# A change to a kernel

A Trainium2 kernel in Tile for eight cores. Each change is traced through the code before it is run; then its result is given, and at the end why.

## The inputs

From the reference program:

~~~python
kernel_name = 'mk_flamingo_gated_d1_seqx_r8_7691e2'
~~~

The reference program's inputs, by name, type and shape, before any split over the cores:

~~~text
x: bfloat16 [8, 56, 128]
ctx_1024: bfloat16 [8, 1500, 128]
g_xattn: bfloat16 [1]
g_ffn: bfloat16 [1]
L0_xattn_w_q: bfloat16 [128, 128]
L0_xattn_w_k: bfloat16 [128, 128]
L0_xattn_w_v: bfloat16 [128, 128]
L0_xattn_w_o: bfloat16 [128, 128]
L0_ffn_gate_w: bfloat16 [8, 128]
L0_ffn_gate_up_w: bfloat16 [8, 1024, 128]
L0_ffn_down_w: bfloat16 [8, 128, 512]
~~~

## The kernel

This version passes the check below.

~~~python
import math
import ml_dtypes
import numpy as np
from concourse import mybir
BF = mybir.dt.bfloat16
F32 = mybir.dt.float32
ACTF = mybir.ActivationFunctionType
ALU = mybir.AluOpType
T, S, D, H, HD = 56, 1500, 128, 16, 8
E, F = 8, 512
KT, KS = 12, 125
EPS = 1e-5
def input_shard_spec():
    sh = ("core_a", "core_b", "hbm")
    return {"x": (sh, None, None), "ctx_1024": (sh, None, None)}
def kernel(tc, ins, outs):
    nc = tc.nc
    x_in, ctx_in = ins["x"], ins["ctx_1024"]
    out = outs[0]
    j = np.arange(128)
    mask8 = ((j[:, None] // 8) % 8 == np.arange(8)[None, :]).astype(np.float32)
    mask4 = ((j[:, None] // 8) % 4 == np.arange(4)[None, :]).astype(np.float32)
    constf = nc.inline_tensor(np.concatenate([mask8, mask4, np.eye(128, dtype=np.float32)], axis=1), name="constf")
    constb = nc.inline_tensor(np.eye(128, dtype=np.float32).astype(ml_dtypes.bfloat16), name="constb")
    with (
        tc.sbuf_pool(name="sb", bufs=1) as sb,
        tc.sbuf_pool(name="wk", bufs=4) as wk,
        tc.psum_pool(name="ps", bufs=3) as ps,
        tc.psum_pool(name="pa", bufs=1) as pa,
    ):
        x_t = sb.tile([T, D], BF, name="x_t")
        nc.scalar.dma_start(out=x_t[:], in_=x_in[0])
        wq_t = sb.tile([128, 128], BF, name="wq_t")
        nc.scalar.dma_start(out=wq_t[:], in_=ins["L0_xattn_w_q"][:, :])
        idb = sb.tile([128, 128], BF, name="idb")
        nc.gpsimd.dma_start(out=idb[:], in_=constb[:])
        cf = sb.tile([128, 140], F32, name="cf")
        nc.gpsimd.dma_start(out=cf[:], in_=constf[:])
        wk_t = sb.tile([128, 128], BF, name="wk_t")
        nc.scalar.dma_start(out=wk_t[:], in_=ins["L0_xattn_w_k"][:, :])
        wv_t = sb.tile([128, 128], BF, name="wv_t")
        nc.gpsimd.dma_start(out=wv_t[:], in_=ins["L0_xattn_w_v"][:, :])
        wo_t = sb.tile([128, 128], BF, name="wo_t")
        nc.gpsimd.dma_start(out=wo_t[:], in_=ins["L0_xattn_w_o"][:, :])
        gw_t = sb.tile([E, 128], BF, name="gw_t")
        nc.gpsimd.dma_start(out=gw_t[:], in_=ins["L0_ffn_gate_w"][:, :])
        g_t = sb.tile([T, 2], BF, name="g_t")
        nc.gpsimd.dma_start(out=g_t[:, 0:1], in_=ins["g_xattn"][:].partition_broadcast(T))
        nc.gpsimd.dma_start(out=g_t[:, 1:2], in_=ins["g_ffn"][:].partition_broadcast(T))
        ctxT = sb.tile([128, 1536], BF, name="ctxT")
        ctxT2 = sb.tile([128, 16], BF, name="ctxT2")
        nc.sync.dma_start_transpose(out=ctxT[:, 0:1488], in_=ctx_in[0, 0:1488, :])
        nc.sync.dma_start_transpose(out=ctxT2[:, :], in_=ctx_in[0, 1484:1500, :])
        guT = sb.tile([128, E * 2 * F], BF, name="guT")
        gu_flat = ins["L0_ffn_gate_up_w"][:, :, :].rearrange("e f h -> (e f) h")
        for i in range(4):
            nc.sync.dma_start_transpose(out=guT[:, i * 2048:(i + 1) * 2048], in_=gu_flat[i * 2048:(i + 1) * 2048, :])
        dnT = sb.tile([128, 4, E * 128], BF, name="dnT")
        dn_flat = ins["L0_ffn_down_w"][:, :, :].rearrange("e h f -> (e h) f")
        for i in range(2):
            nc.sync.dma_start_transpose(out=dnT[:, :, i * 512:(i + 1) * 512], in_=dn_flat[i * 512:(i + 1) * 512, :])
        m8 = cf[:, 0:8]
        m4 = cf[:, 8:12]
        idf = cf[:, 12:140]
        ones = sb.tile([128, 128], BF, name="ones")
        nc.gpsimd.memset(ones[:], 1.0)
        eps_t = sb.tile([T, 1], F32, name="eps_t")
        nc.gpsimd.memset(eps_t[:], -0.5)
        tg = sb.tile([T, 2], F32, name="tg")
        nc.scalar.activation(tg[:], g_t[:], ACTF.Tanh)
        def layernorm(dst, src, nm):
            st = wk.tile([T, 6], F32, name="st" + nm)
            mv = wk.tile([T, 2], F32, name="mv" + nm)
            ve = wk.tile([T, 1], F32, name="ve" + nm)
            rs = wk.tile([T, 1], F32, name="rs" + nm)
            nc.vector.bn_stats(out=st[:], in_=src)
            nc.vector.bn_aggr(out=mv[:], in_=st[:])
            nc.vector.tensor_scalar_add(out=ve[:], in0=mv[:, 1:2], scalar1=EPS)
            nc.gpsimd.tensor_tensor(out=rs[:], in0=ve[:], in1=eps_t[:], op=ALU.pow)
            nc.vector.tensor_scalar(out=dst, in0=src, scalar1=mv[:, 0:1], scalar2=rs[:], op0=ALU.subtract, op1=ALU.mult)
        def transpose_in(w, rows, name):
            p = ps.tile([128, 128], BF, tag="s", name="tp" + name)
            nc.tensor.transpose(p[:, 0:rows], w, idb[0:rows, 0:rows])
            o = sb.tile([128, rows], BF, name="o" + name)
            nc.vector.tensor_copy(o[:], p[:, 0:rows])
            return o
        wqT = transpose_in(wq_t[:], 128, "wqT")
        wkT = transpose_in(wk_t[:], 128, "wkT")
        xn = sb.tile([T, D], BF, name="xn")
        layernorm(xn[:], x_t[:], "1")
        xnT = transpose_in(xn[:], T, "xnT")
        q_ps = ps.tile([128, 2, 512], F32, tag="s", name="q_ps")
        nc.tensor.matmul(q_ps[:, 0, 0:T], lhsT=wqT[:], rhs=xnT[:], start=True, stop=True)
        qbd = sb.tile([128, 8, T], BF, name="qbd")
        nc.vector.scalar_tensor_tensor(
            out=qbd[:], in0=q_ps[:, 0:1, 0:T].broadcast_to([128, 8, T]), scalar=1.0 / math.sqrt(HD),
            in1=m8.unsqueeze(2).broadcast_to([128, 8, T]), op0=ALU.mult, op1=ALU.mult)
        wvT = transpose_in(wv_t[:], 128, "wvT")
        nc.vector.tensor_copy(ctxT[:, 1488:1500], ctxT2[:, 4:16])
        kT = sb.tile([128, 1536], BF, name="kT")
        vv = sb.tile([128, KT, 128], BF, name="vv")
        for c in range(3):
            kp = ps.tile([128, 2, 512], F32, tag="s", name="kp")
            nc.tensor.matmul(kp[:, 0, 0:500], lhsT=wkT[:], rhs=ctxT[:, c * 500:(c + 1) * 500], start=True, stop=True)
            nc.vector.tensor_copy(kT[:, c * 500:(c + 1) * 500], kp[:, 0, 0:500])
            vp = ps.tile([128, 2, 512], F32, tag="s", name="vp")
            for i in range(4):
                k = c * 4 + i
                nc.tensor.matmul(vp[0:KS, 0, i * 128:(i + 1) * 128], lhsT=ctxT[:, k * KS:(k + 1) * KS], rhs=wvT[:], start=True, stop=True)
            nc.vector.tensor_copy(vv[0:KS, c * 4:(c + 1) * 4, :], vp[0:KS, 0, :].rearrange("p (a b) -> p a b", a=4))
        acc = pa.tile([128, 512], F32, name="acc")
        qb = qbd[:].rearrange("p a b -> p (a b)")
        def scores(k):
            s = ps.tile([128, 2, 512], F32, tag="s", name="s")
            for r in range(2):
                nc.tensor.matmul(s[0:KS, r, 0:448], lhsT=kT[64 * r:64 * r + 64, k * KS:(k + 1) * KS], rhs=qb[64 * r:64 * r + 64, :], start=True, stop=True)
            return s
        def expo(s):
            p = wk.tile([128, 2, 448], BF, tag="p", name="p")
            nc.scalar.activation(p[0:KS], s[0:KS, :, 0:448], ACTF.Exp)
            return p
        def attnv(k, p):
            pf = p[:].rearrange("p a b -> p (a b)")
            for w in range(2):
                for g in range(4):
                    lhs = vv[0:KS, k, 32 * g:32 * g + 32] if w == 0 else ones[0:KS, 0:32]
                    nc.tensor.matmul(acc[32 * g:32 * g + 32, w * 224:(w + 1) * 224], lhsT=lhs, rhs=pf[0:KS, 224 * g:224 * (g + 1)],
                                     start=(k == 0 and w == 0), stop=(k == KT - 1), skip_group_check=True, tile_position=(0, 32 * g))
        for k in range(KT):
            attnv(k, expo(scores(k)))
        woT = transpose_in(wo_t[:], 128, "woT")
        gwT_p = ps.tile([128, 128], BF, tag="s", name="gwT_p")
        nc.tensor.transpose(gwT_p[:, 0:E], gw_t[:], idb[0:E, 0:E])
        gwT = sb.tile([128, E], F32, name="gwT")
        nc.vector.tensor_copy(gwT[:], gwT_p[:, 0:E])
        rinv = sb.tile([128, 224], F32, name="rinv")
        nc.vector.reciprocal(rinv[:], acc[:, 224:448])
        om = sb.tile([128, 4, T], F32, name="om")
        nc.vector.tensor_tensor(out=om[:], in0=acc[:, 0:224].rearrange("p (a b) -> p a b", a=4), in1=m4.unsqueeze(2).broadcast_to([128, 4, T]), op=ALU.mult)
        on = sb.tile([128, 4, T], BF, name="on")
        nc.vector.tensor_tensor(out=on[:], in0=om[:], in1=rinv[:].rearrange("p (a b) -> p a b", a=4), op=ALU.mult)
        wo_ps = pa.tile([128, 512], F32, tag="acc", name="wo_ps")
        for hh in range(4):
            nc.tensor.matmul(wo_ps[0:T, 0:128], lhsT=on[:, hh, :], rhs=woT[:], start=(hh == 0), stop=(hh == 3))
        x1 = sb.tile([T, D], F32, name="x1")
        nc.vector.scalar_tensor_tensor(out=x1[:], in0=wo_ps[0:T, 0:128], scalar=tg[:, 0:1], in1=x_t[:], op0=ALU.mult, op1=ALU.add)
        xn2 = sb.tile([T, D], F32, name="xn2")
        layernorm(xn2[:], x1[:], "2")
        t2 = ps.tile([128, 128], F32, tag="s", name="t2")
        nc.tensor.transpose(t2[:, 0:T], xn2[:], idf[0:T, 0:T])
        x2b = sb.tile([128, T], BF, name="x2b")
        nc.vector.tensor_copy(x2b[:], t2[:, 0:T])
        x2f = sb.tile([128, T], F32, name="x2f")
        nc.scalar.copy(x2f[:], t2[:, 0:T])
        lg = pa.tile([128, 512], F32, tag="misc", name="lg")
        nc.tensor.matmul(lg[0:T, 0:E], lhsT=x2f[:], rhs=gwT[:], start=True, stop=True)
        lgs = sb.tile([T, E], F32, name="lgs")
        nc.vector.tensor_copy(lgs[:], lg[0:T, 0:E])
        mx = sb.tile([T, 8], F32, name="mx")
        nc.vector.max(out=mx[:], in_=lgs[:])
        dl = sb.tile([T, 1], F32, name="dl")
        nc.vector.tensor_tensor(out=dl[:], in0=mx[:, 0:1], in1=mx[:, 1:2], op=ALU.subtract)
        th = sb.tile([T, 1], F32, name="th")
        nc.scalar.activation(th[:], dl[:], ACTF.Tanh, scale=0.5)
        w1 = sb.tile([T, 1], F32, name="w1")
        nc.vector.tensor_scalar(out=w1[:], in0=th[:], scalar1=0.5, scalar2=0.5, op0=ALU.mult, op1=ALU.add)
        w2 = sb.tile([T, 1], F32, name="w2")
        nc.vector.tensor_scalar(out=w2[:], in0=th[:], scalar1=-0.5, scalar2=0.5, op0=ALU.mult, op1=ALU.add)
        c2 = sb.tile([T, E], F32, name="c2")
        nc.vector.tensor_scalar(out=c2[:], in0=lgs[:], scalar1=mx[:, 1:2], scalar2=w2[:], op0=ALU.is_equal, op1=ALU.mult)
        c1 = sb.tile([T, E], F32, name="c1")
        nc.vector.tensor_scalar(out=c1[:], in0=lgs[:], scalar1=mx[:, 0:1], scalar2=w1[:], op0=ALU.is_equal, op1=ALU.mult)
        cc = sb.tile([T, E], F32, name="cc")
        nc.vector.tensor_tensor(out=cc[:], in0=c1[:], in1=c2[:], op=ALU.add)
        dg = sb.tile([T, E, T], BF, name="dg")
        nc.vector.tensor_tensor(out=dg[:], in0=cc[:].unsqueeze(2).broadcast_to([T, E, T]),
                                in1=idf[0:T, 0:T].unsqueeze(1).broadcast_to([T, E, T]), op=ALU.mult)
        cb = pa.tile([128, 512], F32, tag="misc", name="cb")
        nc.tensor.matmul(cb[:, 0:448], lhsT=ones[0:T, :], rhs=dg[:].rearrange("p a b -> p (a b)"), start=True, stop=True)
        xs = sb.tile([128, E, T], BF, name="xs")
        nc.vector.tensor_tensor(out=xs[:], in0=cb[:, 0:448].rearrange("p (a b) -> p a b", a=E),
                                in1=x2b[:].unsqueeze(1).broadcast_to([128, E, T]), op=ALU.mult)
        y_ps = pa.tile([128, 512], F32, tag="acc", name="y_ps")
        for ep in range(4):
            gp = ps.tile([128, 2, 512], F32, tag="s", name="gp")
            for half in range(2):
                for ei in range(2):
                    e = ep * 2 + ei
                    for fc in range(4):
                        col = e * 1024 + half * 512 + fc * 128
                        dst = gp[:, half, (ei * 4 + fc) * T:(ei * 4 + fc + 1) * T]
                        rhs = x2b[:] if half == 0 else xs[:, e, :]
                        nc.tensor.matmul(dst, lhsT=guT[:, col:col + 128], rhs=rhs, start=True, stop=True)
            gl = wk.tile([128, 448], F32, tag="gl", name="gl")
            nc.scalar.activation(gl[:], gp[:, 0, 0:448], ACTF.Gelu)
            h = wk.tile([128, 8, T], BF, tag="h", name="h")
            nc.vector.tensor_tensor(out=h[:].rearrange("p a b -> p (a b)"), in0=gp[:, 1, 0:448], in1=gl[:], op=ALU.mult)
            for ei in range(2):
                e = ep * 2 + ei
                for fc in range(4):
                    nc.tensor.matmul(y_ps[0:T, 0:128], lhsT=h[:, ei * 4 + fc, :], rhs=dnT[:, fc, e * 128:(e + 1) * 128],
                                     start=(ep == 0 and ei == 0 and fc == 0), stop=(ep == 3 and ei == 1 and fc == 3))
        yo = sb.tile([T, D], BF, name="yo")
        nc.vector.scalar_tensor_tensor(out=yo[:], in0=y_ps[0:T, 0:128], scalar=tg[:, 1:2], in1=x1[:], op0=ALU.mult, op1=ALU.add)
        every = sb.tile([T, 8, D], BF, name="every")
        with tc.collective(replica_groups=[list(range(8))], shared_outs=[every[:]], sems=1) as cc_:
            (recv,) = cc_.sems
            inc = cc_.remote_dma_broadcast_einops(every[:], yo[:], remote_sem=recv, repeat="R p f -> S p R f")
            cc_.wait_inc(recv, inc, acquire=[every[:]])
        nc.sync.dma_start(out=out[:, :, :].rearrange("r p f -> p r f"), in_=every[:])
~~~

## The check

Each version is built for the chip and then run in the instruction-level simulator with its race detector on. The run must end, and the outputs must be finite and agree with the reference within bounds. A version can fail by a data race, a semaphore race, a deadlock, NaN or inf, wrong values, a read of memory that it has not written, or a refusal by the build. The simulator fills memory that was never written with NaN and refuses most reads of bytes that still belong to an earlier tile. Tile gives a tile its slot at its first write; tiles of one tag take their slots in the order in which the code first writes them, while other ready work may be reordered; a deadlock over slots is found when the kernel is built.

## Change 1, to the kernel above

~~~diff
--- before.py
+++ after.py
@@ -1,15 +1,18 @@
 import math
-import ml_dtypes
-import numpy as np
 from concourse import mybir
 BF = mybir.dt.bfloat16
 F32 = mybir.dt.float32
 ACTF = mybir.ActivationFunctionType
 ALU = mybir.AluOpType
+ENG = mybir.EngineType
 T, S, D, H, HD = 56, 1500, 128, 16, 8
 E, F = 8, 512
-KT, KS = 12, 125
+TP = 64
+KS = 128
+KT = 12
+ROWS = [min(KS, S - k * KS) for k in range(KT)]
 EPS = 1e-5
+BANK = 2048
 def input_shard_spec():
     sh = ("core_a", "core_b", "hbm")
     return {"x": (sh, None, None), "ctx_1024": (sh, None, None)}
@@ -17,194 +20,335 @@
     nc = tc.nc
     x_in, ctx_in = ins["x"], ins["ctx_1024"]
     out = outs[0]
-    j = np.arange(128)
-    mask8 = ((j[:, None] // 8) % 8 == np.arange(8)[None, :]).astype(np.float32)
-    mask4 = ((j[:, None] // 8) % 4 == np.arange(4)[None, :]).astype(np.float32)
-    constf = nc.inline_tensor(np.concatenate([mask8, mask4, np.eye(128, dtype=np.float32)], axis=1), name="constf")
-    constb = nc.inline_tensor(np.eye(128, dtype=np.float32).astype(ml_dtypes.bfloat16), name="constb")
+    pe, ve, ac, gp = nc.tensor, nc.vector, nc.scalar, nc.gpsimd
     with (
         tc.sbuf_pool(name="sb", bufs=1) as sb,
-        tc.sbuf_pool(name="wk", bufs=4) as wk,
-        tc.psum_pool(name="ps", bufs=3) as ps,
-        tc.psum_pool(name="pa", bufs=1) as pa,
+        tc.psum_pool(name="ps", bufs=1) as ps,
     ):
-        x_t = sb.tile([T, D], BF, name="x_t")
-        nc.scalar.dma_start(out=x_t[:], in_=x_in[0])
-        wq_t = sb.tile([128, 128], BF, name="wq_t")
-        nc.scalar.dma_start(out=wq_t[:], in_=ins["L0_xattn_w_q"][:, :])
-        idb = sb.tile([128, 128], BF, name="idb")
-        nc.gpsimd.dma_start(out=idb[:], in_=constb[:])
-        cf = sb.tile([128, 140], F32, name="cf")
-        nc.gpsimd.dma_start(out=cf[:], in_=constf[:])
-        wk_t = sb.tile([128, 128], BF, name="wk_t")
-        nc.scalar.dma_start(out=wk_t[:], in_=ins["L0_xattn_w_k"][:, :])
-        wv_t = sb.tile([128, 128], BF, name="wv_t")
-        nc.gpsimd.dma_start(out=wv_t[:], in_=ins["L0_xattn_w_v"][:, :])
-        wo_t = sb.tile([128, 128], BF, name="wo_t")
-        nc.gpsimd.dma_start(out=wo_t[:], in_=ins["L0_xattn_w_o"][:, :])
-        gw_t = sb.tile([E, 128], BF, name="gw_t")
-        nc.gpsimd.dma_start(out=gw_t[:], in_=ins["L0_ffn_gate_w"][:, :])
-        g_t = sb.tile([T, 2], BF, name="g_t")
-        nc.gpsimd.dma_start(out=g_t[:, 0:1], in_=ins["g_xattn"][:].partition_broadcast(T))
-        nc.gpsimd.dma_start(out=g_t[:, 1:2], in_=ins["g_ffn"][:].partition_broadcast(T))
-        ctxT = sb.tile([128, 1536], BF, name="ctxT")
-        ctxT2 = sb.tile([128, 16], BF, name="ctxT2")
-        nc.sync.dma_start_transpose(out=ctxT[:, 0:1488], in_=ctx_in[0, 0:1488, :])
-        nc.sync.dma_start_transpose(out=ctxT2[:, :], in_=ctx_in[0, 1484:1500, :])
-        guT = sb.tile([128, E * 2 * F], BF, name="guT")
-        gu_flat = ins["L0_ffn_gate_up_w"][:, :, :].rearrange("e f h -> (e f) h")
-        for i in range(4):
-            nc.sync.dma_start_transpose(out=guT[:, i * 2048:(i + 1) * 2048], in_=gu_flat[i * 2048:(i + 1) * 2048, :])
-        dnT = sb.tile([128, 4, E * 128], BF, name="dnT")
-        dn_flat = ins["L0_ffn_down_w"][:, :, :].rearrange("e h f -> (e h) f")
-        for i in range(2):
-            nc.sync.dma_start_transpose(out=dnT[:, :, i * 512:(i + 1) * 512], in_=dn_flat[i * 512:(i + 1) * 512, :])
-        m8 = cf[:, 0:8]
-        m4 = cf[:, 8:12]
-        idf = cf[:, 12:140]
-        ones = sb.tile([128, 128], BF, name="ones")
-        nc.gpsimd.memset(ones[:], 1.0)
-        eps_t = sb.tile([T, 1], F32, name="eps_t")
-        nc.gpsimd.memset(eps_t[:], -0.5)
-        tg = sb.tile([T, 2], F32, name="tg")
-        nc.scalar.activation(tg[:], g_t[:], ACTF.Tanh)
-        def layernorm(dst, src, nm):
-            st = wk.tile([T, 6], F32, name="st" + nm)
-            mv = wk.tile([T, 2], F32, name="mv" + nm)
-            ve = wk.tile([T, 1], F32, name="ve" + nm)
-            rs = wk.tile([T, 1], F32, name="rs" + nm)
-            nc.vector.bn_stats(out=st[:], in_=src)
-            nc.vector.bn_aggr(out=mv[:], in_=st[:])
-            nc.vector.tensor_scalar_add(out=ve[:], in0=mv[:, 1:2], scalar1=EPS)
-            nc.gpsimd.tensor_tensor(out=rs[:], in0=ve[:], in1=eps_t[:], op=ALU.pow)
-            nc.vector.tensor_scalar(out=dst, in0=src, scalar1=mv[:, 0:1], scalar2=rs[:], op0=ALU.subtract, op1=ALU.mult)
-        def transpose_in(w, rows, name):
-            p = ps.tile([128, 128], BF, tag="s", name="tp" + name)
-            nc.tensor.transpose(p[:, 0:rows], w, idb[0:rows, 0:rows])
-            o = sb.tile([128, rows], BF, name="o" + name)
-            nc.vector.tensor_copy(o[:], p[:, 0:rows])
-            return o
-        wqT = transpose_in(wq_t[:], 128, "wqT")
-        wkT = transpose_in(wk_t[:], 128, "wkT")
-        xn = sb.tile([T, D], BF, name="xn")
-        layernorm(xn[:], x_t[:], "1")
-        xnT = transpose_in(xn[:], T, "xnT")
-        q_ps = ps.tile([128, 2, 512], F32, tag="s", name="q_ps")
-        nc.tensor.matmul(q_ps[:, 0, 0:T], lhsT=wqT[:], rhs=xnT[:], start=True, stop=True)
-        qbd = sb.tile([128, 8, T], BF, name="qbd")
-        nc.vector.scalar_tensor_tensor(
-            out=qbd[:], in0=q_ps[:, 0:1, 0:T].broadcast_to([128, 8, T]), scalar=1.0 / math.sqrt(HD),
-            in1=m8.unsqueeze(2).broadcast_to([128, 8, T]), op0=ALU.mult, op1=ALU.mult)
-        wvT = transpose_in(wv_t[:], 128, "wvT")
-        nc.vector.tensor_copy(ctxT[:, 1488:1500], ctxT2[:, 4:16])
-        kT = sb.tile([128, 1536], BF, name="kT")
-        vv = sb.tile([128, KT, 128], BF, name="vv")
-        for c in range(3):
-            kp = ps.tile([128, 2, 512], F32, tag="s", name="kp")
-            nc.tensor.matmul(kp[:, 0, 0:500], lhsT=wkT[:], rhs=ctxT[:, c * 500:(c + 1) * 500], start=True, stop=True)
-            nc.vector.tensor_copy(kT[:, c * 500:(c + 1) * 500], kp[:, 0, 0:500])
-            vp = ps.tile([128, 2, 512], F32, tag="s", name="vp")
-            for i in range(4):
-                k = c * 4 + i
-                nc.tensor.matmul(vp[0:KS, 0, i * 128:(i + 1) * 128], lhsT=ctxT[:, k * KS:(k + 1) * KS], rhs=wvT[:], start=True, stop=True)
-            nc.vector.tensor_copy(vv[0:KS, c * 4:(c + 1) * 4, :], vp[0:KS, 0, :].rearrange("p (a b) -> p a b", a=4))
-        acc = pa.tile([128, 512], F32, name="acc")
-        qb = qbd[:].rearrange("p a b -> p (a b)")
-        def scores(k):
-            s = ps.tile([128, 2, 512], F32, tag="s", name="s")
+        def bank(name, b, n=1, dt=F32):
+            per = 512 if dt == F32 else 1024
+            shape = [128, per] if n == 1 else [128, n, per]
+            return ps.tile(shape, dt, name=name, offset=b * BANK)
+        def sbt(shape, dt, name):
+            return sb.tile(shape, dt, name=name)
+        with tc.manual_schedule(engines={ENG.PE, ENG.Activation, ENG.DVE, ENG.Pool, ENG.SP}):
+            ac.preload_act_table_set("natural_log_exp_and_others")
+            x_t = sbt([T, D], BF, "x_t")
+            nc.sync.dma_start(out=x_t[:], in_=x_in[0])
+            ctxT = sbt([128, 1536], BF, "ctxT")
+            nc.sync.dma_start_transpose(out=ctxT[:, 0:512], in_=ctx_in[0, 0:512, :])
+            nc.sync.dma_start_transpose(out=ctxT[:, 512:1488], in_=ctx_in[0, 512:1488, :])
+            ctxT2 = sbt([128, 16], BF, "ctxT2")
+            nc.sync.dma_start_transpose(out=ctxT2[:, :], in_=ctx_in[0, 1484:1500, :])
+            wq_t = sbt([128, 128], BF, "wq_t")
+            ac.dma_start(out=wq_t[:], in_=ins["L0_xattn_w_q"][:, :])
+            wk_t = sbt([128, 128], BF, "wk_t")
+            ac.dma_start(out=wk_t[:], in_=ins["L0_xattn_w_k"][:, :])
+            onesb = sbt([128, 128], BF, "onesb")
+            gp.memset(onesb[:], 1.0)
+            idb = sbt([128, 128], BF, "idb")
+            gp.affine_select(out=idb[:], in_=onesb[:], pattern=[[-1, 128]], compare_op=ALU.is_equal, fill=0.0, base=0, channel_multiplier=1)
+            wv_t = sbt([128, 128], BF, "wv_t")
+            gp.dma_start(out=wv_t[:], in_=ins["L0_xattn_w_v"][:, :])
+            m16 = sbt([128, H, T], BF, "m16")
+            m16a = sbt([128, H, T], BF, "m16a")
+            ve.memset(m16a[:], 1.0)
+            wrm = sbt([128, 512], BF, "wrm")
+            ve.memset(wrm[:], 0.5)
+            gp.affine_select(out=m16[:], in_=m16a[:], pattern=[[-8, H], [0, T]], compare_op=ALU.is_ge, fill=0.0, base=0, channel_multiplier=1)
+            gp.affine_select(out=m16[:], in_=m16[:], pattern=[[8, H], [0, T]], compare_op=ALU.is_ge, fill=0.0, base=7, channel_multiplier=-1)
+            g_t = sbt([128, 2], BF, "g_t")
+            gp.dma_start(out=g_t[:, 0:1], in_=ins["g_xattn"][:].partition_broadcast(128))
+            gp.dma_start(out=g_t[:, 1:2], in_=ins["g_ffn"][:].partition_broadcast(128))
+            wo_t = sbt([128, 128], BF, "wo_t")
+            gp.dma_start(out=wo_t[:], in_=ins["L0_xattn_w_o"][:, :])
+            gw_t = sbt([E, 128], BF, "gw_t")
+            gp.dma_start(out=gw_t[:], in_=ins["L0_ffn_gate_w"][:, :])
+            vv = sbt([128, KT, 8, 17], BF, "vv")
+            gp.memset(vv[:, :, :, 16:17], 1.0)
+            pbuf = [sbt([128, H, TP], BF, f"pbuf{i}") for i in range(3)]
+            for i in range(3):
+                gp.memset(pbuf[i][:, :, T:TP], 1.0)
+            onesd = sbt([128, 128], F32, "onesd")
+            gp.memset(onesd[:], 1.0 / D)
+            idf = sbt([128, 128], F32, "idf")
+            gp.tensor_copy(idf[:], idb[:])
+            pm = sbt([128, 2], F32, "pm")
+            gp.memset(pm[:], 1.0)
+            ccb = sbt([128, E], BF, "ccb")
+            gp.memset(ccb[:], 0.0)
+            guT = sbt([128, E * 2 * F], BF, "guT")
+            gu_flat = ins["L0_ffn_gate_up_w"][:, :, :].rearrange("e f h -> (e f) h")
+            for i in range(4):
+                nc.sync.dma_start_transpose(out=guT[:, i * 2048:(i + 1) * 2048], in_=gu_flat[i * 2048:(i + 1) * 2048, :])
+            dnT = sbt([128, 4, E * 128], BF, "dnT")
+            dn_flat = ins["L0_ffn_down_w"][:, :, :].rearrange("e h f -> (e h) f")
+            for i in range(2):
+                nc.sync.dma_start_transpose(out=dnT[:, :, i * 512:(i + 1) * 512], in_=dn_flat[i * 512:(i + 1) * 512, :])
+            nwarm = [0]
+            def warm(b, n, cols=512):
+                for _ in range(n):
+                    w = ps.tile([128, 512], F32, name=f"warm{nwarm[0]}", offset=b * BANK)
+                    nwarm[0] += 1
+                    pe.matmul(w[:, 0:cols], lhsT=wrm[:, 0:128], rhs=wrm[:, 0:cols], start=True, stop=True)
+            def mm(o, l, r, start=True, stop=True, **kw):
+                pe.matmul(o, lhsT=l, rhs=r, start=start, stop=stop, **kw)
+            warm(7, 5)
+            t_wq = bank("t_wq", 0, dt=BF)
+            pe.transpose(t_wq[:, 0:128], wq_t[:], idb[:])
+            t_wk = bank("t_wk", 1, dt=BF)
+            pe.transpose(t_wk[:, 0:128], wk_t[:], idb[:])
+            st = sbt([T, 6], F32, "st")
+            mv = sbt([T, 2], F32, "mv")
+            lnv = sbt([T, 1], F32, "lnv")
+            rs = sbt([T, 1], F32, "rs")
+            ve.bn_stats(out=st[:], in_=x_t[:])
+            ve.bn_aggr(out=mv[:], in_=st[:])
+            epsb = sbt([128, 1], F32, "epsb")
+            ve.memset(epsb[:], EPS)
+            ac.activation(lnv[:], mv[:, 1:2], ACTF.Ln, bias=epsb[0:T, :])
+            ac.activation(rs[:], lnv[:], ACTF.Exp, scale=-0.5)
+            wqT = sbt([128, 128], BF, "wqT")
+            ve.tensor_copy(wqT[:], t_wq[:, 0:128])
+            wkT = sbt([128, 128], BF, "wkT")
+            ve.tensor_copy(wkT[:], t_wk[:, 0:128])
+            xn = sbt([T, D], BF, "xn")
+            ve.tensor_scalar(out=xn[:], in0=x_t[:], scalar1=mv[:, 0:1], scalar2=rs[:], op0=ALU.subtract, op1=ALU.mult)
+            warm(7, 1)
+            t_xn = bank("t_xn", 2, dt=BF)
+            pe.transpose(t_xn[:, 0:T], xn[:], idb[0:T, 0:T])
+            xnT = sbt([128, T], BF, "xnT")
+            ve.tensor_copy(xnT[:], t_xn[:, 0:T])
+            kT = sbt([128, 1536], BF, "kT")
+            def kproj(c, b):
+                n = min(512, S - c * 512)
+                kp = bank(f"kp{c}", b)
+                mm(kp[:, 0:n], wkT[:], ctxT[:, c * 512:c * 512 + n])
+                return kp, n
+            kp0, _ = kproj(0, 5)
+            ac.copy(kT[:, 0:512], kp0[:, :])
+            q_ps = bank("q_ps", 3)
+            mm(q_ps[:, 0:T], wqT[:], xnT[:])
+            qs = sbt([128, T], BF, "qs")
+            ve.tensor_scalar_mul(out=qs[:], in0=q_ps[:, 0:T], scalar1=1.0 / math.sqrt(HD))
+            qbd = sbt([128, H, T], BF, "qbd")
             for r in range(2):
-                nc.tensor.matmul(s[0:KS, r, 0:448], lhsT=kT[64 * r:64 * r + 64, k * KS:(k + 1) * KS], rhs=qb[64 * r:64 * r + 64, :], start=True, stop=True)
-            return s
-        def expo(s):
-            p = wk.tile([128, 2, 448], BF, tag="p", name="p")
-            nc.scalar.activation(p[0:KS], s[0:KS, :, 0:448], ACTF.Exp)
-            return p
-        def attnv(k, p):
-            pf = p[:].rearrange("p a b -> p (a b)")
-            for w in range(2):
-                for g in range(4):
-                    lhs = vv[0:KS, k, 32 * g:32 * g + 32] if w == 0 else ones[0:KS, 0:32]
-                    nc.tensor.matmul(acc[32 * g:32 * g + 32, w * 224:(w + 1) * 224], lhsT=lhs, rhs=pf[0:KS, 224 * g:224 * (g + 1)],
-                                     start=(k == 0 and w == 0), stop=(k == KT - 1), skip_group_check=True, tile_position=(0, 32 * g))
-        for k in range(KT):
-            attnv(k, expo(scores(k)))
-        woT = transpose_in(wo_t[:], 128, "woT")
-        gwT_p = ps.tile([128, 128], BF, tag="s", name="gwT_p")
-        nc.tensor.transpose(gwT_p[:, 0:E], gw_t[:], idb[0:E, 0:E])
-        gwT = sb.tile([128, E], F32, name="gwT")
-        nc.vector.tensor_copy(gwT[:], gwT_p[:, 0:E])
-        rinv = sb.tile([128, 224], F32, name="rinv")
-        nc.vector.reciprocal(rinv[:], acc[:, 224:448])
-        om = sb.tile([128, 4, T], F32, name="om")
-        nc.vector.tensor_tensor(out=om[:], in0=acc[:, 0:224].rearrange("p (a b) -> p a b", a=4), in1=m4.unsqueeze(2).broadcast_to([128, 4, T]), op=ALU.mult)
-        on = sb.tile([128, 4, T], BF, name="on")
-        nc.vector.tensor_tensor(out=on[:], in0=om[:], in1=rinv[:].rearrange("p (a b) -> p a b", a=4), op=ALU.mult)
-        wo_ps = pa.tile([128, 512], F32, tag="acc", name="wo_ps")
-        for hh in range(4):
-            nc.tensor.matmul(wo_ps[0:T, 0:128], lhsT=on[:, hh, :], rhs=woT[:], start=(hh == 0), stop=(hh == 3))
-        x1 = sb.tile([T, D], F32, name="x1")
-        nc.vector.scalar_tensor_tensor(out=x1[:], in0=wo_ps[0:T, 0:128], scalar=tg[:, 0:1], in1=x_t[:], op0=ALU.mult, op1=ALU.add)
-        xn2 = sb.tile([T, D], F32, name="xn2")
-        layernorm(xn2[:], x1[:], "2")
-        t2 = ps.tile([128, 128], F32, tag="s", name="t2")
-        nc.tensor.transpose(t2[:, 0:T], xn2[:], idf[0:T, 0:T])
-        x2b = sb.tile([128, T], BF, name="x2b")
-        nc.vector.tensor_copy(x2b[:], t2[:, 0:T])
-        x2f = sb.tile([128, T], F32, name="x2f")
-        nc.scalar.copy(x2f[:], t2[:, 0:T])
-        lg = pa.tile([128, 512], F32, tag="misc", name="lg")
-        nc.tensor.matmul(lg[0:T, 0:E], lhsT=x2f[:], rhs=gwT[:], start=True, stop=True)
-        lgs = sb.tile([T, E], F32, name="lgs")
-        nc.vector.tensor_copy(lgs[:], lg[0:T, 0:E])
-        mx = sb.tile([T, 8], F32, name="mx")
-        nc.vector.max(out=mx[:], in_=lgs[:])
-        dl = sb.tile([T, 1], F32, name="dl")
-        nc.vector.tensor_tensor(out=dl[:], in0=mx[:, 0:1], in1=mx[:, 1:2], op=ALU.subtract)
-        th = sb.tile([T, 1], F32, name="th")
-        nc.scalar.activation(th[:], dl[:], ACTF.Tanh, scale=0.5)
-        w1 = sb.tile([T, 1], F32, name="w1")
-        nc.vector.tensor_scalar(out=w1[:], in0=th[:], scalar1=0.5, scalar2=0.5, op0=ALU.mult, op1=ALU.add)
-        w2 = sb.tile([T, 1], F32, name="w2")
-        nc.vector.tensor_scalar(out=w2[:], in0=th[:], scalar1=-0.5, scalar2=0.5, op0=ALU.mult, op1=ALU.add)
-        c2 = sb.tile([T, E], F32, name="c2")
-        nc.vector.tensor_scalar(out=c2[:], in0=lgs[:], scalar1=mx[:, 1:2], scalar2=w2[:], op0=ALU.is_equal, op1=ALU.mult)
-        c1 = sb.tile([T, E], F32, name="c1")
-        nc.vector.tensor_scalar(out=c1[:], in0=lgs[:], scalar1=mx[:, 0:1], scalar2=w1[:], op0=ALU.is_equal, op1=ALU.mult)
-        cc = sb.tile([T, E], F32, name="cc")
-        nc.vector.tensor_tensor(out=cc[:], in0=c1[:], in1=c2[:], op=ALU.add)
-        dg = sb.tile([T, E, T], BF, name="dg")
-        nc.vector.tensor_tensor(out=dg[:], in0=cc[:].unsqueeze(2).broadcast_to([T, E, T]),
-                                in1=idf[0:T, 0:T].unsqueeze(1).broadcast_to([T, E, T]), op=ALU.mult)
-        cb = pa.tile([128, 512], F32, tag="misc", name="cb")
-        nc.tensor.matmul(cb[:, 0:448], lhsT=ones[0:T, :], rhs=dg[:].rearrange("p a b -> p (a b)"), start=True, stop=True)
-        xs = sb.tile([128, E, T], BF, name="xs")
-        nc.vector.tensor_tensor(out=xs[:], in0=cb[:, 0:448].rearrange("p (a b) -> p a b", a=E),
-                                in1=x2b[:].unsqueeze(1).broadcast_to([128, E, T]), op=ALU.mult)
-        y_ps = pa.tile([128, 512], F32, tag="acc", name="y_ps")
-        for ep in range(4):
-            gp = ps.tile([128, 2, 512], F32, tag="s", name="gp")
-            for half in range(2):
+                ve.tensor_tensor(out=qbd[:, 8 * r:8 * r + 8, :], in0=qs[:].unsqueeze(1).broadcast_to([128, 8, T]),
+                                 in1=m16[:, 8 * r:8 * r + 8, :], op=ALU.mult)
+            qb = qbd[:].rearrange("p a b -> p (a b)")
+            def scores(k):
+                s = bank(f"s{k}", 2 * (k % 3), 2)
+                n = ROWS[k]
+                for r in range(2):
+                    mm(s[0:n, r, 0:448], kT[:, k * KS:k * KS + n], qb[:, 448 * r:448 * (r + 1)])
+                return s
+            def expo(k, s, halves=False):
+                n = ROWS[k]
+                p = pbuf[k % 3]
+                if halves:
+                    for r in range(2):
+                        ac.activation(p[0:n, 8 * r:8 * r + 8, 0:T], s[0:n, r, 0:448].rearrange("p (a b) -> p a b", a=8), ACTF.Exp)
+                else:
+                    ac.activation(p[0:n].rearrange("p (r a) b -> p r a b", r=2)[:, :, :, 0:T],
+                                  s[0:n, :, 0:448].rearrange("p r (a b) -> p r a b", a=8), ACTF.Exp)
+            def vproj(c, b):
+                vp = bank(f"vp{c}", b)
+                for i in range(4):
+                    k = 4 * c + i
+                    mm(vp[0:ROWS[k], i * 128:(i + 1) * 128], ctxT[:, k * KS:k * KS + ROWS[k]], wvT[:])
+                return vp
+            def vevac(c, vp):
+                def cp(r, a, b_):
+                    ve.tensor_copy(vv[0:r, 4 * c + a:4 * c + b_, :, 0:16], vp[0:r, a * 128:b_ * 128].rearrange("p (k c d) -> p k c d", k=b_ - a, d=16))
+                if c < 2:
+                    cp(128, 0, 4)
+                else:
+                    cp(128, 0, 3)
+                    cp(ROWS[11], 3, 4)
+            acc = bank("acc", 6)
+            def attnv(k):
+                n = ROWS[k]
+                p = pbuf[k % 3]
+                for c in range(8):
+                    mm(acc[:, c * 17:(c + 1) * 17], p[0:n, 2 * c:2 * c + 2, :].rearrange("p a b -> p (a b)"), vv[0:n, k, c, :],
+                       start=(k == 0 and c == 0), stop=(k == KT - 1), skip_group_check=True)
+            st_ = {}
+            st_[0] = scores(0)
+            expo(0, st_[0], True)
+            t_wv = bank("t_wv", 7, dt=BF)
+            pe.transpose(t_wv[:, 0:128], wv_t[:], idb[:])
+            wvT = sbt([128, 128], BF, "wvT")
+            ve.tensor_copy(wvT[:], t_wv[:, 0:128])
+            st_[1] = scores(1)
+            expo(1, st_[1])
+            vp0 = vproj(0, 7)
+            vevac(0, vp0)
+            st_[2] = scores(2)
+            expo(2, st_[2])
+            attnv(0)
+            ve.tensor_copy(ctxT[:, 1488:1500], ctxT2[:, 4:16])
+            st_[3] = scores(3)
+            expo(3, st_[3])
+            kp1, _ = kproj(1, 7)
+            ve.tensor_copy(kT[:, 512:1024], kp1[:, :])
+            eg = sbt([128, 2], F32, "eg")
+            ac.activation(eg[:], g_t[:], ACTF.Exp, scale=2.0)
+            eg1 = sbt([128, 2], F32, "eg1")
+            tg = sbt([128, 2], F32, "tg")
+            attnv(1)
+            st_[4] = scores(4)
+            expo(4, st_[4])
+            vp1 = vproj(1, 7)
+            vevac(1, vp1)
+            attnv(2)
+            st_[5] = scores(5)
+            expo(5, st_[5])
+            kp2, n2 = kproj(2, 7)
+            ve.tensor_copy(kT[:, 1024:1500], kp2[:, 0:n2])
+            attnv(3)
+            st_[6] = scores(6)
+            expo(6, st_[6])
+            vp2 = vproj(2, 7)
+            vevac(2, vp2)
+            attnv(4)
+            st_[7] = scores(7)
+            expo(7, st_[7])
+            ve.tensor_scalar_add(out=eg1[:], in0=eg[:], scalar1=1.0)
+            ve.reciprocal(tg[:], eg1[:])
+            ve.tensor_scalar(out=tg[:], in0=tg[:], scalar1=-2.0, scalar2=1.0, op0=ALU.mult, op1=ALU.add)
+            t_wo = bank("t_wo", 7, dt=BF)
+            pe.transpose(t_wo[:, 0:128], wo_t[:], idb[:])
+            hm = sbt([128, 2], F32, "hm")
+            m16s = m16[:, :, 0:1].rearrange("p (c h) one -> p h (c one)", h=2)
+            ve.reduce_sum(out=hm[:], in_=m16s, axis=mybir.AxisListType.X)
+            wos = sbt([128, 1], F32, "wos")
+            ve.reduce_sum(out=wos[:], in_=t_wo[:, 0:128], axis=mybir.AxisListType.X)
+            ve.tensor_scalar_mul(out=wos[:], in0=wos[:], scalar1=1.0 / D)
+            woN = sbt([128, 2, 128], BF, "woN")
+            woC = sbt([128, 2, 128], BF, "woC")
+            for hh in range(2):
+                ve.tensor_scalar_mul(out=woN[:, hh, :], in0=t_wo[:, 0:128], scalar1=hm[:, hh:hh + 1])
+                ve.tensor_scalar(out=woC[:, hh, :], in0=t_wo[:, 0:128], scalar1=wos[:], scalar2=hm[:, hh:hh + 1], op0=ALU.subtract, op1=ALU.mult)
+            attnv(5)
+            st_[8] = scores(8)
+            expo(8, st_[8])
+            xc = sbt([T, D], F32, "xc")
+            ve.tensor_scalar_sub(out=xc[:], in0=x_t[:], scalar1=mv[:, 0:1])
+            t_xc = bank("t_xc", 7)
+            pe.transpose(t_xc[:, 0:T], xc[:], idf[0:T, 0:T])
+            xcT = sbt([128, T], F32, "xcT")
+            ve.tensor_copy(xcT[:], t_xc[:, 0:T])
+            attnv(6)
+            st_[9] = scores(9)
+            expo(9, st_[9])
+            t_gw = bank("t_gw", 7, dt=BF)
+            pe.transpose(t_gw[:, 0:E], gw_t[:], idb[0:E, 0:E])
+            gwT = sbt([128, E], F32, "gwT")
+            ve.tensor_copy(gwT[:], t_gw[:, 0:E])
+            attnv(7)
+            st_[10] = scores(10)
+            expo(10, st_[10])
+            attnv(8)
+            st_[11] = scores(11)
+            expo(11, st_[11])
+            attnv(9)
+            attnv(10)
+            warm(0, 2)
+            attnv(11)
+            accv = acc[:, 0:136].rearrange("p (c d) -> p c d", c=8)
+            ri = sbt([128, 8], F32, "ri")
+            ve.reciprocal(ri[:], accv[:, :, 16])
+            on = sbt([128, 8, 16], BF, "on")
+            ve.tensor_tensor(out=on[:], in0=accv[:, :, 0:16], in1=ri[:].unsqueeze(2).broadcast_to([128, 8, 16]), op=ALU.mult)
+            warm(0, 2)
+            t_on = bank("t_on", 1, dt=BF)
+            pe.transpose(t_on[:, 0:128], on[:].rearrange("p a b -> p (a b)"), idb[:])
+            onT = sbt([128, 128], BF, "onT")
+            ve.tensor_copy(onT[:], t_on[:, 0:128])
+            warm(0, 1)
+            oc = bank("oc", 2)
+            for hh in range(2):
+                mm(oc[:, 0:T], woC[:, hh, :], onT[:, hh * TP:hh * TP + T], start=(hh == 0), stop=(hh == 1))
+            x1c = sbt([128, T], F32, "x1c")
+            ve.scalar_tensor_tensor(out=x1c[:], in0=oc[:, 0:T], scalar=tg[:, 0:1], in1=xcT[:], op0=ALU.mult, op1=ALU.add)
+            sq = sbt([128, T], F32, "sq")
+            ve.tensor_tensor(out=sq[:], in0=x1c[:], in1=x1c[:], op=ALU.mult)
+            onat = bank("onat", 3)
+            for hh in range(2):
+                mm(onat[0:T, 0:128], onT[:, hh * TP:hh * TP + T], woN[:, hh, :], start=(hh == 0), stop=(hh == 1))
+            vb = bank("vb", 4)
+            mm(vb[:, 0:T], onesd[:], sq[:])
+            lg = bank("lg", 5)
+            mm(lg[0:T, 0:E], x1c[:], gwT[:])
+            vt = bank("vt", 7)
+            mm(vt[0:T, 0:1], sq[:], onesd[:, 0:1])
+            lb = sbt([128, T], F32, "lb")
+            ac.activation(lb[:], vb[:, 0:T], ACTF.Ln, bias=epsb[:])
+            lt = sbt([T, 1], F32, "lt")
+            ac.activation(lt[:], vt[0:T, 0:1], ACTF.Ln, bias=epsb[0:T, :])
+            rb = sbt([128, T], F32, "rb")
+            ac.activation(rb[:], lb[:], ACTF.Exp, scale=-0.5)
+            rt = sbt([T, 1], F32, "rt")
+            ac.activation(rt[:], lt[:], ACTF.Exp, scale=-0.5)
+            mx = sbt([T, 8], F32, "mx")
+            ve.max(out=mx[:], in_=lg[0:T, 0:E])
+            dl = sbt([T, 1], F32, "dl")
+            ve.tensor_tensor(out=dl[:], in0=mx[:, 1:2], in1=mx[:, 0:1], op=ALU.subtract)
+            ex = sbt([T, 1], F32, "ex")
+            ac.activation(ex[:], dl[:], ACTF.Exp, scale=rt[:])
+            x2b = sbt([128, T], BF, "x2b")
+            ve.tensor_tensor(out=x2b[:], in0=x1c[:], in1=rb[:], op=ALU.mult)
+            s1 = sbt([T, E], F32, "s1")
+            ve.tensor_scalar(out=s1[:], in0=lg[0:T, 0:E], scalar1=mx[:, 0:1], scalar2=None, op0=ALU.is_ge)
+            p1 = sbt([T, E], F32, "p1")
+            ve.scalar_tensor_tensor(out=p1[:], in0=lg[0:T, 0:E], scalar=mx[:, 1:2], in1=s1[:], op0=ALU.is_ge, op1=ALU.subtract)
+            p2 = sbt([T, E], F32, "p2")
+            ve.tensor_tensor(out=p2[:], in0=s1[:], in1=p1[:], op=ALU.subtract)
+            den = sbt([T, 1], F32, "den")
+            ve.tensor_scalar_add(out=den[:], in0=ex[:], scalar1=1.0)
+            w1 = sbt([T, 1], F32, "w1")
+            ve.reciprocal(w1[:], den[:])
+            ve.scalar_tensor_tensor(out=ccb[0:T, :], in0=p2[:], scalar=w1[:], in1=p1[:], op0=ALU.mult, op1=ALU.add)
+            warm(6, 4)
+            G, U = [], []
+            for i in range(4):
+                G.append(bank(f"G{i}", i))
+            cb = bank("cb", 7)
+            def ffn_mm(dst, i, half, rhs):
                 for ei in range(2):
-                    e = ep * 2 + ei
+                    e = 2 * i + ei
                     for fc in range(4):
                         col = e * 1024 + half * 512 + fc * 128
-                        dst = gp[:, half, (ei * 4 + fc) * T:(ei * 4 + fc + 1) * T]
-                        rhs = x2b[:] if half == 0 else xs[:, e, :]
-                        nc.tensor.matmul(dst, lhsT=guT[:, col:col + 128], rhs=rhs, start=True, stop=True)
-            gl = wk.tile([128, 448], F32, tag="gl", name="gl")
-            nc.scalar.activation(gl[:], gp[:, 0, 0:448], ACTF.Gelu)
-            h = wk.tile([128, 8, T], BF, tag="h", name="h")
-            nc.vector.tensor_tensor(out=h[:].rearrange("p a b -> p (a b)"), in0=gp[:, 1, 0:448], in1=gl[:], op=ALU.mult)
-            for ei in range(2):
-                e = ep * 2 + ei
-                for fc in range(4):
-                    nc.tensor.matmul(y_ps[0:T, 0:128], lhsT=h[:, ei * 4 + fc, :], rhs=dnT[:, fc, e * 128:(e + 1) * 128],
-                                     start=(ep == 0 and ei == 0 and fc == 0), stop=(ep == 3 and ei == 1 and fc == 3))
-        yo = sb.tile([T, D], BF, name="yo")
-        nc.vector.scalar_tensor_tensor(out=yo[:], in0=y_ps[0:T, 0:128], scalar=tg[:, 1:2], in1=x1[:], op0=ALU.mult, op1=ALU.add)
-        every = sb.tile([T, 8, D], BF, name="every")
-        with tc.collective(replica_groups=[list(range(8))], shared_outs=[every[:]], sems=1) as cc_:
-            (recv,) = cc_.sems
-            inc = cc_.remote_dma_broadcast_einops(every[:], yo[:], remote_sem=recv, repeat="R p f -> S p R f")
-            cc_.wait_inc(recv, inc, acquire=[every[:]])
-        nc.sync.dma_start(out=out[:, :, :].rearrange("r p f -> p r f"), in_=every[:])
+                        mm(dst[:, (ei * 4 + fc) * T:(ei * 4 + fc + 1) * T], guT[:, col:col + 128], rhs(e))
+            gl = [sbt([128, 448], BF, f"gl{i}") for i in range(4)]
+            for i in range(4):
+                ffn_mm(G[i], i, 0, lambda e: x2b[:])
+                ac.activation(gl[i][:], G[i][:, 0:448], ACTF.Gelu)
+            for e in range(E):
+                mm(cb[:, e * T:(e + 1) * T], ccb[:, e:e + 1].broadcast_to([128, 128]), idb[:, 0:T])
+            xs = sbt([128, E, T], BF, "xs")
+            for r in range(2):
+                ve.tensor_tensor(out=xs[:, 4 * r:4 * r + 4, :], in0=cb[:, 224 * r:224 * r + 224].rearrange("p (a b) -> p a b", a=4),
+                                 in1=x2b[:].unsqueeze(1).broadcast_to([128, 4, T]), op=ALU.mult)
+            x1 = sbt([T, D], F32, "x1")
+            ve.scalar_tensor_tensor(out=x1[:], in0=onat[0:T, 0:128], scalar=tg[0:T, 0:1], in1=x_t[:], op0=ALU.mult, op1=ALU.add)
+            hb = [sbt([128, 8, T], BF, f"hb{i}") for i in range(4)]
+            for i in range(4):
+                u = bank(f"U{i}", [4, 5, 6, 7][i])
+                ffn_mm(u, i, 1, lambda e: xs[:, e, :])
+                ve.tensor_tensor(out=hb[i][:].rearrange("p a b -> p (a b)"), in0=u[:, 0:448], in1=gl[i][:], op=ALU.mult)
+            y_ps = bank("y_ps", 0)
+            for i in range(4):
+                for ei in range(2):
+                    e = 2 * i + ei
+                    for fc in range(4):
+                        mm(y_ps[0:T, 0:128], hb[i][:, ei * 4 + fc, :], dnT[:, fc, e * 128:(e + 1) * 128],
+                           start=(e == 0 and fc == 0), stop=(e == E - 1 and fc == 3))
+            yo = sbt([T, D], BF, "yo")
+            ve.scalar_tensor_tensor(out=yo[:], in0=y_ps[0:T, 0:128], scalar=tg[0:T, 1:2], in1=x1[:], op0=ALU.mult, op1=ALU.add)
+            every = sbt([T, 8, D], BF, "every")
+            with tc.collective(replica_groups=[list(range(8))], shared_outs=[every[:]], sems=1) as cc_:
+                (recv,) = cc_.sems
+                inc = cc_.remote_dma_broadcast_einops(every[:], yo[:], remote_sem=recv, repeat="R p f -> S p R f")
+                cc_.wait_inc(recv, inc, acquire=[every[:]])
+            nc.sync.dma_start(out=out[:, :, :].rearrange("r p f -> p r f"), in_=every[:])
~~~

### Trace

1. Hunks in order.
 - Header: numpy and constant tables go; `KS = 128`, `KT = 12`, `ROWS`, `TP = 64`, `BANK = 2048` arrive.
 - Pools: one SBUF pool and one PSUM pool with `bufs=1`. PSUM tiles get fixed places through `offset=b * BANK`.
 - `tc.manual_schedule(...)` covers all five engines.
 - Masks `m16`, `idb` come from `affine_select`; `vv` gains a 17th column; `pbuf` has three buffers; `onesd`, `ccb` are new.
 - LayerNorm uses Ln and Exp on ScalarE.
 - Attention: keys split by 128, scores in banks 0-5, `acc` in bank 6, bank 7 for projections and transposes.
 - Tail: `oc`, `onat`, `vb`, `lg`, `vt` in banks 2, 3, 4, 5, 7; routing from unnormalised logits.
 - FFN: `G0..G3` in banks 0-3, `cb` in 7, `U0..U3` in 4-7, `y_ps` in 0.
 - The collective and final DMA keep their form.

2. Chunk sizes. `ROWS[k] = min(128, 1500 - 128k)`: 128 for k=0..10 and 92 for k=11. `kproj` gives 512, 512, 476 columns. `scores(3)` ends at column 512, inside `kp0`'s copy; `scores(4)` begins at 512, after `kT[:, 512:1024]` is written; `scores(8)` begins at 1024, after the copy to 1500. All three key writes come before their reads.

3. Is the context tail filled? The transposes write 0:512 and 512:1488; 976 rows are a multiple of 16. `ctxT2` holds rows 1484..1499, so `ctxT2[:, 4:16]` is 1488..1499. The copy precedes `kproj(2, 7)` and `vproj(2, 7)` in the code, closing it.

4. Are any attention operands unwritten? `pbuf` columns 56:64 come from `gp.memset(pbuf[i][:, :, T:TP], 1.0)`, and columns 0:56 from `expo` on rows 0:n. For k=11 only rows 0:92 are read. `vv` column 16 is memset, columns 0:16 come from `vevac`, whose last call writes `cp(ROWS[11], 3, 4)`. Buffer reuse: `expo(3)` writes `pbuf[0]` after `attnv(0)`; `expo(4)` writes `pbuf[1]` after `attnv(1)`; `expo(11)` writes `pbuf[2]` after `attnv(8)`. Nothing unwritten is read.

5. Accumulation in `acc`. Eight groups of 17 columns use 136 fp32 columns of bank 6. Only k=0, c=0 has start. The Trainium skill's PSUM page says such a first matmul clears the bits of the bank and quadrants written, here all 128 partitions, and a later matmul without the flag overwrites clear columns. Groups c=1..7 at k=0 therefore overwrite, and later k add. This is the permitted idiom with disjoint columns.

6. Arithmetic of the attention tail. `acc` row hh*64+t holds head 2c+hh over both heads' 16 channels; column 16 is the denominator. After transposition, row c*16+d is a channel, and `hm` keeps channels whose head parity is hh. `woC` subtracts the mean over outputs, so `x1c` is the centred residual. `onat` is the uncentred product needed for `x1`. The gate `1 - 2/(1+exp(2g))` equals tanh(g). The values are consistent.

7. Routing. `p1 = (lg >= m2) - s1` marks the second expert; `p2*w1 + p1` equals `s1*w1 + p1*(1-w1)`. `ex` uses scale `rt`, which restores the normalisation. `ccb` rows 56..127 are zero from the memset, so the `cb` matmul with `idb[:, 0:T]` gives `ccb[t,e]`. This agrees with the old softmax over two.

8. Operand legality. GpSimd touches only SBUF here. PSUM inputs per VectorE instruction: `p1` reads `lg` with scalar and `in1` in SBUF; `on` reads one PSUM tensor. The bf16 PSUM tiles are transpose outputs with even column counts: 128, 56, 8. No refusal appears from these lines.

9. PSUM banks up to the tail. `t_wq` 0 and `t_wk` 1 are read before `s0` writes 0-1. `t_xn` 2 and `q_ps` 3 are read before `s1`. `kp0` 5 is read before `s2` writes 4-5. `s3` reuses 0-1 after `expo(0)`. In bank 7 the sequence t_wv, vp0, kp1, vp1, kp2, vp2, t_wo, t_xc, t_gw, vt each has its reader before the next writer. `warm(0, 2)` follows `expo(9)`; `warm(6, 4)` follows the reads of `acc`. No reader lags behind a later tenant so far.

10. The same test for the FFN banks. G0 at bank 0 follows warm tiles. G1 at bank 1 follows `t_on`, read into `onT`. G2 at bank 2 follows `oc`, read for `x1c`. G3 at bank 3 follows `onat = bank("onat", 3)`. Who reads `onat`? The only reader is `ve.scalar_tensor_tensor(out=x1[:], in0=onat[0:T, 0:128], ...)`, and that line stands after `ffn_mm(G[i], i, 0, lambda e: x2b[:])` for i=3, after the `cb` loop, and after both `xs` instructions. The new tenant's first write thus comes in the code before the old tile's last read.

11. Could the engines still slide past each other? Follow the waits.
 - TensorE: the first matmul of G3 needs bank 3, held by `onat` until `x1` has been computed.
 - VectorE: `x1` stands behind the two `xs` instructions in code order.
 - `xs` reads `cb`, written by `mm(cb[:, e * T:(e + 1) * T], ...)`.
 - TensorE: those `cb` matmuls stand behind all G3 matmuls.
 With TensorE and VectorE both named in `manual_schedule`, no printed line lets `x1` move ahead of `xs`, nor `cb` ahead of G3. The loop is G3 → x1 → xs → cb → G3. Both engines are in order: the skill says matmuls complete in program order and VectorE is a strict FIFO. The cycle does not depend on timing.

12. Might another result come from the same place? If the fixed offset made the tile take the bytes without waiting, `x1` would read bank 3 after G3 owns it, and the read would be refused or its values would be G3's. How an explicit offset treats overlap is not printed, but slots are given at first write and a slot is freed only after all accessors, which points to the cycle.

13. Remaining banks. U0 at 4 follows `vb`, read by `lb`; U1 at 5 follows `lg`, last read by `p1`; U2 at 6 follows warm tiles; U3 at 7 follows `cb`, read by `xs`. `y_ps` at 0 follows G0, read into `gl[0]`. `yo` and the collective keep the old dependencies. Only bank 3 is wrong.

14. Weighing. The arithmetic, chunks and buffers hold. The one fault is bank 3: G3 is placed over `onat` before its sole read, and the read is locked behind work that follows G3 on TensorE. It holds on every schedule the code order permits and would be met when the kernel is built. The forecast is a deadlock over the slot; a refused stale read is the second possibility.

Verdict before the run: it deadlocks (chance of passing: 5 in 100).

### Result

The version deadlocked.

~~~text
concourse.bass_interp.DeadlockException: Deadlock detected!
Tile G3_483 (needed by I-516, InstMatmult from kernel.py::95) is waiting for a slot of tag 'offset=6144 bytes=2048 bufs=1 align_bytes=32' of pool 'ps' (bufs=1); all of that tag's slots are held by onat_436.
If the tiles on a line above must be live at the same time, raise bufs= for their tag or give some of them another tag.
If tiles on the same bytes must be live at the same time, give one of them other bytes, for example with offset= or a larger ring window.
Core 0, ins I-517, InstMatmult from kernel.py::95 deadlocked waiting for instruction I-516, InstMatmult from kernel.py::95 to start in instruction I-517
Core 0, ins I-518, InstMatmult from kernel.py::95 deadlocked waiting for instruction I-516, InstMatmult from kernel.py::95 to start in instruction I-518
~~~

## Trying a fix

Steps 10 and 11 found this cycle. `G3_483`, needed by I-516, waits for offset=6144 bytes, 3 × `BANK`, held by `onat_436`; I-517 and I-518 queue behind I-516. The `x1` read must precede G3's first write and `xs` in the code.

~~~diff
--- before.py
+++ after.py
@@ -310,4 +310,6 @@
             ve.reciprocal(w1[:], den[:])
             ve.scalar_tensor_tensor(out=ccb[0:T, :], in0=p2[:], scalar=w1[:], in1=p1[:], op0=ALU.mult, op1=ALU.add)
+            x1 = sbt([T, D], F32, "x1")
+            ve.scalar_tensor_tensor(out=x1[:], in0=onat[0:T, 0:128], scalar=tg[0:T, 0:1], in1=x_t[:], op0=ALU.mult, op1=ALU.add)
             warm(6, 4)
             G, U = [], []
@@ -331,6 +333,4 @@
                 ve.tensor_tensor(out=xs[:, 4 * r:4 * r + 4, :], in0=cb[:, 224 * r:224 * r + 224].rearrange("p (a b) -> p a b", a=4),
                                  in1=x2b[:].unsqueeze(1).broadcast_to([128, 4, T]), op=ALU.mult)
-            x1 = sbt([T, D], F32, "x1")
-            ve.scalar_tensor_tensor(out=x1[:], in0=onat[0:T, 0:128], scalar=tg[0:T, 0:1], in1=x_t[:], op0=ALU.mult, op1=ALU.add)
             hb = [sbt([128, 8, T], BF, f"hb{i}") for i in range(4)]
             for i in range(4):
~~~

At its new place `x1` needs only `onat`, `tg` and `x_t`, all produced earlier, so VectorE frees bank 3 without waiting for G3 or `cb`. No tile or byte is added. Banks 0, 1, 2 and 4 to 7 already have their last reads before the next tenant. The deadlock may have hidden wrong values in attention or routing, or a fault in the collective; the recount finds none, which favours a pass. Chance of passing: 85 in 100.

The patched version passed the check.

The pass confirms that moving `x1` clears the deadlock and that no second fault hid behind it for the check; the patched version was not run on a chip. The patch cures the fault. "must precede G3's first write and `xs`" is too strict: by the cycle, standing before `xs` is enough, so directly ahead of `xs` is another place, untested. `xs` now stands behind `x1` on VectorE; nothing else of the change is given up.

## Why change 1 failed

The deciding rule is that tiles placed by offset over the same bytes keep their first writes in program order, each waiting for the last use of the tile written earlier there. It is settled from the tools' source, and the run shows that wait. Before the change, `x1` read `wo_ps` ahead of the FFN in the code, and the gate matmuls used tag `"s"`, not the `"acc"` slot of `wo_ps`, whose next tenant was `y_ps`.

On a chip. The build stops while the instructions are being ordered, so no program exists and nothing reaches a chip.

The trace in hindsight. Steps 10 and 11 decided it.

Step 12 left open whether a fixed offset would take the bytes without waiting; the settled rule and the message show that it waits for the earlier tile's last use. Step 11 rested partly on `manual_schedule` keeping written order, whose code is not printed. Step 13's "Only bank 3 is wrong" fits the patched version, where only `x1` moved.

To carry over. When PSUM tiles get fixed offsets under a manual order, find each old tile's last use and check that neither it nor anything ahead of it on its own engine waits, directly or through other engines, for the new tile's first write or for work queued behind that write on the writer's engine.
